# A change to a kernel

A Trainium2 kernel in raw Bass. Each change is traced through the code before it is run; then its result is given, and at the end why.

## The inputs

The reference program's inputs, by name, type and shape:

~~~text
L0_attn_x: float32 [2, 1024, 128]
L0_attn_wq: float32 [16, 64, 128]
L0_attn_wk: float32 [16, 64, 128]
L0_attn_wv: float32 [16, 64, 128]
L0_attn_wo: float32 [128, 1024]
L0_ffn_Wqkv: float32 [6, 128, 3072]
L0_ffn_q_scale: float32 [6, 64]
L0_ffn_k_scale: float32 [6, 64]
L0_ffn_Wo: float32 [6, 1024, 128]
L0_ffn_ln_g: float32 [6, 128]
L0_ffn_ln_b: float32 [6, 128]
L0_ffn_W1: float32 [6, 128, 682]
L0_ffn_b1: float32 [6, 682]
L0_ffn_W2: float32 [6, 341, 128]
L0_ffn_b2: float32 [6, 128]
L1_attn_norm_w: float32 [128]
L1_attn_Wq: float32 [128, 1024]
L1_attn_Wkv: float32 [128, 2048]
L1_attn_Wo: float32 [1024, 128]
L1_attn_q_gamma: float32 [16, 64]
L1_attn_k_gamma: float32 [16, 64]
L1_ffn_router_w: float32 [16, 128]
L1_ffn_bias: float32 [16]
L1_ffn_gate_w: float32 [16, 128, 128]
L1_ffn_up_w: float32 [16, 128, 128]
L1_ffn_down_w: float32 [16, 128, 128]
L1_ffn_sh_gate_w: float32 [128, 256]
L1_ffn_sh_up_w: float32 [128, 256]
L1_ffn_sh_down_w: float32 [256, 128]
~~~

## The kernel

This version passes the check below. Parts that the changes do not touch are left out, as marked.

~~~python
from contextlib import ExitStack
import numpy as np
import concourse.bass as bass
from concourse import mybir
from concourse.alu_op_type import AluOpType as ALU
F32 = mybir.dt.float32
BF16 = mybir.dt.bfloat16
ACT = mybir.ActivationFunctionType
AX = mybir.AxisListType
P = 128
B, S, D = 2, 1024, 128
N = B * S
NT = N // P
H, DH = 16, 64
PAIRS = H // 2
LAYERS = 6
WIN = 32
FFN_IN = int(D * 4 * 2 / 3)
FFN_PARTS = [(i * P, min(P, FFN_IN - i * P)) for i in range(-(-FFN_IN // P))]
NF = len(FFN_PARTS)
CH = 512
NCH = N // CH
E, F = 16, 128
NE = E + 2
GROUPS, TOP_GROUPS, TOP_K, ROUTE_SCALE = 4, 2, 4, 2.5
LN_EPS = 1e-5
RMS_EPS = float(np.finfo(np.float32).eps)
NEG = -1e30
# ... lines 29 to 35 stand in the diff
    shape[axis] = n
    return a.broadcast_to(shape)
class Chain:
    def __init__(self, engine, sem, start=0):
        self.engine, self.sem, self.start, self.count = engine, sem, start, 0
    def link(self, instruction):
        instruction.then_inc(self.sem, 1)
        self.count += 1
        self.engine.wait_ge(self.sem, self.start + self.count)
def start_semaphores(nc, m, sems):
    with nc.Block() as block:
        @block.gpsimd
        def _(pool):
            for i, sem in enumerate(sems):
                nc.gpsimd.memset(m.scratch[:, i:i + 1], 0.0).then_inc(sem, START)
class Memory:
    pass
def tensors(ctx, nc, prefix):
    def sb(name, shape, dt=F32):
        return ctx.enter_context(nc.sbuf_tensor(prefix + name, shape, dt))
    def ps(name, shape, dt=F32):
        return ctx.enter_context(nc.psum_tensor(prefix + name, shape, dt))
    def sem(name):
        return ctx.enter_context(nc.semaphore(prefix + name))
    return sb, ps, sem
def norm_statistics(nc, dve, link, x, stats, mv, count):
    for t in range(count):
        last = nc.vector.bn_stats(stats[:, t, :], x[:, t, :])
    link(last)
    for t in range(count):
        last = nc.vector.bn_aggr(mv[:, t, :], stats[:, t, :])
    link(last)
def load_and_norm(nc, m, d):
    with ExitStack() as ctx:
        sb, ps, sem = tensors(ctx, nc, "n0_")
# ... lines 71 to 78 left out
        x_in, const_in, pow_in, ready, dchain, rstd_ready, xn_ready, xnT_ps = map(sem, (
            "x_in", "const_in", "pow_in", "ready", "dchain", "rstd_ready", "xn_ready", "xnT_ps"))
        xT_ready, zeros = sem("xT_ready"), sem("zeros")
        block = ctx.enter_context(nc.Block())
        @block.sync
        def _(sp):
            sp.dma_start(m.x[:, :, :], d["x"].rearrange("(t p) d -> p t d", p=P)).then_inc(x_in, 16)
            sp.dma_start(m.ident[:, :], d["ident"]).then_inc(const_in, 16)
# ... lines 87 to 94 left out
        def _(pool):
            nc.gpsimd.memset(m.minus_half[:, :], -0.5).then_inc(ready, 1)
# ... lines 97 to 102 left out
            for b in range(B):
                nc.gpsimd.tensor_tensor(m.rot[:, b * 8:b * 8 + 8, :, :], m.rot_base[:, :, :, :],
                                        spread(m.rot_scale[:, :, :], 1, 8), ALU.mult).then_inc(zeros, 1)
            pool.wait_ge(dchain, 3)
            pool.wait_ge(ready, 1)
            nc.gpsimd.tensor_tensor(rstd[:, :], veps[:, :], m.minus_half[:, 0:NT], ALU.pow).then_inc(rstd_ready, 1)
        @block.vector
        def _(dve):
            chain = Chain(dve, dchain)
# ... lines 112 to 115 left out
            for t in range(NT):
                nc.vector.tensor_scalar(xn[:, t, :], m.x[:, t, :], mv[:, t, 0:1], rstd[:, t:t + 1],
                                        ALU.subtract, ALU.mult).then_inc(xn_ready, 1)
        @block.tensor
        def _(pe):
            pe.wait_ge(const_in, 6 * 16)
            for t in range(NT):
                pe.wait_ge(xn_ready, t + 1)
                nc.tensor.transpose(psT[:, t // 4, (t % 4) * P:(t % 4 + 1) * P], xn[:, t, :],
                                    m.ident[:, :]).then_inc(xnT_ps, 1)
        @block.scalar
        def _(act):
            act.wait_ge(const_in, 6 * 16)
            nc.scalar.activation(m.identb[:, :], m.ident[:, :], ACT.Copy).then_inc(xT_ready, 1)
            nc.scalar.activation(m.causal[:, :], causal[:, :], ACT.Copy).then_inc(xT_ready, 1)
            nc.scalar.activation(m.band[:, :, :], band[:, :, :], ACT.Copy).then_inc(xT_ready, 1)
# ... lines 132 to 137 left out
def causal_attention(nc, m, d):
    TB = S // P
    STEPS = [(b, qi, e) for b in range(B) for qi in range(TB) for e in range(2)]
    NS = len(STEPS)
# ... lines 142 to 148 left out
    with ExitStack() as ctx:
        sb, ps, sem = tensors(ctx, nc, "a0_")
        w = sb("w", [P, 3, P])
        wo = sb("wo", [P, D])
        QT = sb("QT", [P, N])
        KT = sb("KT", [P, N])
        V = sb("V", [P, NT, P])
        prob = sb("prob", [P, 4, S])
        probT = sb("probT", [P, 2, 2, TB, CH])
        OT = sb("OT", [P, CH])
# ... lines 159 to 161 left out
        psS = ps("psS", [P, 2, S])
        psT = ps("psT", [P, 2, BANK])
        psO = ps("psO", [P, BANK])
        psW = ps("psW", [P, BANK])
        names = ("w_in wo_in proj_ps q_ready k_ready v_ready s_ps max_done exp_done dchain norm_done t_ps "
                 "ev_act ev_dve pv_ps ot_ready wo_ps acc_done").split()
        (w_in, wo_in, proj_ps, q_ready, k_ready, v_ready, s_ps, max_done, exp_done, dchain, norm_done, t_ps,
         ev_act, ev_dve, pv_ps, ot_ready, wo_ps, acc_done) = sems = [sem(name) for name in names]
        start_semaphores(nc, m, sems)
        block = ctx.enter_context(nc.Block())
        def bank(n):
            return psS[:, (n % 4) // 2, ((n % 4) % 2) * BANK:((n % 4) % 2 + 1) * BANK]
        @block.sync
        def _(sp):
            with sp.Fori(0, PAIRS) as g:
                sp.wait_ge(proj_ps, START + g * 12)
                sp.dma_start(w[:, :, :], d["a_wqkv"][bass.ds(g, 1)].rearrange("g d x f -> (g d) x f")).then_inc(w_in, 16)
                sp.wait_ge(wo_ps, START + g * CHUNKS)
                sp.dma_start(wo[:, :], d["a_wo"][bass.ds(g, 1)].rearrange("g f d -> (g f) d")).then_inc(wo_in, 16)
        @block.tensor
        def _(pe):
            def scores(g, s):
                b, qi, e = STEPS[s]
                if s >= 2:
                    pe.wait_ge(exp_done, START + g * NS + s - 1)
                keys = (qi + 1) * P
                h = slice(64 * e, 64 * e + 64)
                for k in range(0, keys, BANK):
                    n = min(BANK, keys - k)
                    diagonal = k + n == keys
                    last = nc.tensor.matmul(psS[:, e, k:k + n], QT[h, b * S + qi * P:b * S + (qi + 1) * P],
                                            KT[h, b * S + k:b * S + k + n], start=True, stop=not diagonal)
                    if diagonal:
                        last = nc.tensor.matmul(psS[:, e, keys - P:keys], m.identb[:, :], m.causal[:, :],
                                                start=False, stop=True)
                last.then_inc(s_ps, 1)
            def transposes(g, s):
                pe.wait_ge(norm_done, START + g * NS + s + 1)
                for r in range(first_group[s], first_group[s + 1]):
                    _, k0, n = groups[r]
                    pe.wait_ge(ev_act if r % 2 == 0 else ev_dve, START + g * (NG // 2) + r // 2)
                    for j in range(n):
                        last = nc.tensor.transpose(psT[:, r % 2, j * P:(j + 1) * P],
                                                   prob[:, s % 4, (k0 + j) * P:(k0 + j + 1) * P], m.ident[:, :])
                    last.then_inc(t_ps, 1)
            def values(g, c):
                b, qc = c // 2, c % 2
                done = first_group[PER_CHUNK * (c + 1)]
                pe.wait_ge(ev_act, START + g * (NG // 2) + (done + 1) // 2)
                pe.wait_ge(ev_dve, START + g * (NG // 2) + done // 2)
                pe.wait_ge(ot_ready, START + g * CHUNKS + c)
                kts = 4 * (qc + 1)
                for kt in range(kts):
                    r0 = max(0, kt - 4 * qc) * P
                    for e in range(2):
                        last = nc.tensor.matmul(psO[64 * e:64 * e + 64, r0:CH], V[:, b * TB + kt, 64 * e:64 * e + 64],
                                                probT[:, c % 2, e, kt, r0:CH], start=kt == 0, stop=kt == kts - 1)
                last.then_inc(pv_ps, 1)
            def project(g, c):
                pe.wait_ge(ot_ready, START + g * CHUNKS + c + 1)
                pe.wait_ge(acc_done, START + g * CHUNKS + c)
                if c == 0:
                    pe.wait_ge(wo_in, START + (g + 1) * 16)
                nc.tensor.matmul(psW[:, :], wo[:, :], OT[:, :], start=True, stop=True).then_inc(wo_ps, 1)
# ... lines 226 to 299 left out
        def _(dve):
            def add_out(g, c):
                b, qc = c // 2, c % 2
                dve.wait_ge(wo_ps, START + g * CHUNKS + c + 1)
                cols = slice(b * S + qc * CH, b * S + (qc + 1) * CH)
                nc.vector.tensor_tensor(m.branchT[:, cols], m.branchT[:, cols], psW[:, :], ALU.add)\
                    .then_inc(acc_done, 1)
# ... lines 307 to 331 left out
def windowed_layers(nc, m, d):
    with ExitStack() as ctx:
        sb, ps, sem = tensors(ctx, nc, "b_")
# ... lines 335 to 340 left out
        k.KT = sb("KT", [P, 2, PAIRS, WIN + P])
# ... lines 342 to 363 left out
class WindowAttention:
# ... lines 365 to 368 left out
    def __init__(self, ctx, nc, k):
        sb, ps, sem = tensors(ctx, nc, "ba_")
        self.sems = [sem(name) for name in self.NAMES]
# ... lines 372 to 376 left out
    def emit(self, nc, m, d, k, layer):
        with ExitStack() as ctx:
            sb, ps, _ = tensors(ctx, nc, "bt_")
            W = H * DH
            xs = sb("xs", [P, 2, P])
            sq = sb("sq", [P, 2, W])
            t1 = sb("t1", [P, 2, W])
            t2 = sb("t2", [P, 2, W])
            ss = sb("ss", [P, 2, H])
            rn = sb("rn", [P, 2, H])
            hat = sb("hat", [P, 2, 2, W])
            QT = sb("QT", [P, PAIRS, P])
            win = sb("win", [P, 2, P // WIN, PAIRS * DH])
            sc = sb("sc", [P, W])
            prob = sb("prob", [P, PAIRS, 2, 2 * WIN])
# ... lines 392 to 396 left out
            OT = sb("OT", [P, PAIRS, P])
# ... lines 398 to 406 left out
            def turn(n, u, what, last):
# ... lines 408 to 410 left out
                half = (u + i) % 2
# ... lines 412 to 438 left out
            def _(pe):
                def project(n, u, what):
                    ps_, third, done = {"v": (psA, 2, s.v_ps), "k": (psB, 1, s.k_ps), "q": (psA, 0, s.q_ps)}[what]
                    if what == "v":
                        pe.wait_ge(s.xs_ready, START + layer * (NT + 1) + n + 1)
                        pe.wait_ge(s.sq_done, START + 2 * (base + n))
                        pe.wait_ge(s.rot_done, START + 2 * (base + n))
                    if what == "q":
                        pe.wait_ge(s.v_ready, START + base + n + 1)
                    for e in range(2):
                        last = nc.tensor.matmul(ps_[:, e * BANK:(e + 1) * BANK], xs[:, u, :],
                                                k.w_qkv[:, third * W + e * BANK:third * W + (e + 1) * BANK],
                                                start=True, stop=True)
                    last.then_inc(done, 1)
                def take_turn(n, u, what, last):
                    number, half, i, order = turn(n, u, what, last)
# ... lines 455 to 467 left out
                def scores(n, u):
# ... lines 469 to 487 left out
                def values(n, u):
                    pe.wait_ge(s.win_in[u], START + (base + n - u) * 80 + 160)
                    pe.wait_ge(s.sub_done, START + base + n + 1)
                    nc.tensor.matmul(psD[:, 0:1], m.identb[:, :], m.identb[:, 0:1], start=True, stop=True)
                    for hp in range(PAIRS):
                        for e in range(2):
                            for w in range(P // WIN):
                                c = e * BANK + hp * DH
                                last = nc.tensor.matmul(
                                    psD[WIN * w:WIN * (w + 1), c:c + DH],
                                    probT[64 * e:64 * e + 64, hp, WIN * w:WIN * (w + 1)],
                                    win[64 * e:64 * e + 64, u, w, hp * DH:(hp + 1) * DH],
                                    start=True, stop=True)
                    last.then_inc(s.o_ps, 1)
# ... lines 502 to 547 left out
            def _(act):
# ... lines 549 to 566 left out
                def turn_out(n, u, what, last, dst):
                    number, half, i, order = turn(n, u, what, last)
                    copy_out(number, half, dst)
                def exponential(n):
                    act.wait_ge(s.sub_done, START + base + n + 1)
                    act.wait_ge(s.sum_done, START + base + n)
                    nc.scalar.activation(prob[:, :, :, :].rearrange("p h e j -> p e h j"),
                                         sc[:, :].rearrange("p (e h j) -> p e h j", e=2, j=2 * WIN), ACT.Exp,
                                         scale=QK_SCALE)\
                        .then_inc(s.exp_done, 1)
# ... lines 577 to 609 left out
            def _(dve):
# ... lines 611 to 630 left out
                def norms(n, what, link):
                    x = {"k": 0, "q": 1}[what]
                    link(n, nc.vector.tensor_reduce(ss[:, x, :], sq[:, x, :].rearrange("p (h f) -> p h f", f=DH), AX.X, ALU.add))
                    nc.vector.tensor_scalar(ss[:, x, :], ss[:, x, :], 1e-24, None, ALU.max).then_inc(s.ss_done, 1)
# ... lines 635 to 639 left out
                def subtract_maximum(n, link):
                    dve.wait_ge(s.s_ps, START + base + n + 1)
                    scores = psD[:, :].rearrange("p (h j) -> p h j", j=2 * WIN)
# ... lines 643 to 646 left out
                def iteration(n, u, projecting, last):
                    counts = [0]
                    before = 5 + CPT * n - (2 if last else 0)
                    def link(_, ins):
                        ins.then_inc(s.dchain, 1)
                        counts[0] += 1
                        dve.wait_ge(s.dchain, START + layer * (CPT * NT) + before + counts[0])
# ... lines 654 to 673 left out
                    number, half, _, _ = turn(n, u, "w", last)
# ... lines 675 to 723 left out
class GatedFfn:
    NAMES = "xs_ready f_ps stat_done rstd_done xn_ready b_ps xnT_ready ga_ps gelu_done h_done y_ps y_done rot_done dchain".split()
    def __init__(self, ctx, nc, k):
        sb, ps, sem = tensors(ctx, nc, "bf_")
        self.sems = [sem(name) for name in self.NAMES]
        (self.xs_ready, self.f_ps, self.stat_done, self.rstd_done, self.xn_ready, self.b_ps, self.xnT_ready,
         self.ga_ps, self.gelu_done, self.h_done, self.y_ps, self.y_done, self.rot_done, self.dchain) = self.sems
    def emit(self, nc, m, d, k, layer):
        with ExitStack() as ctx:
# ... lines 733 to 816 left out
            def _(dve):
                def shift(c):
                    first = c * CH + 1
# ... lines 820 to 824 left out
                def norm(c):
                    chain = Chain(dve, s.dchain, START + layer * (2 * NCH) + 2 * c)
# ... lines 827 to 835 left out
                    nc.vector.tensor_tensor(veps[:, :], veps[:, :], mv[:, :, 1], ALU.add).then_inc(s.stat_done, 1)
# ... lines 837 to 847 left out
                for c in range(NCH):
# ... lines 849 to 852 left out
                    for i, (f0, width) in enumerate(FFN_PARTS):
                        n = c * NF + i
                        dve.wait_ge(s.gelu_done, START + g0 + n + 1)
                        nc.vector.scalar_tensor_tensor(out=h[0:width, c % 2, i, :], in0=psG[0:width, n % 2, 0, :],
                                                       scalar=k.cols[0:width, 3 + i:4 + i], in1=gel[0:width, n % 2, :],
                                                       op0=ALU.add, op1=ALU.mult).then_inc(s.h_done, 1)
                    dve.wait_ge(s.y_ps, START + c0 + c + 1)
                    cols = slice(1 + c * CH, 1 + (c + 1) * CH)
                    nc.vector.scalar_tensor_tensor(out=m.xa[:, cols], in0=psY[:, c % 2, :], scalar=b2,
                                                   in1=m.xb[:, cols], op0=ALU.add, op1=ALU.add).then_inc(s.y_done, 1)
            @block.gpsimd
            def _(pool):
                pool.wait_ge(k.ffn_in, START + (layer + 1) * 64)
                for b in range(B):
                    nc.gpsimd.tensor_tensor(m.rot[:, b * 8:b * 8 + 8, :, :], m.rot_base[:, :, :, :],
                                            spread(m.rot_scale[:, :, :], 1, 8), ALU.mult).then_inc(s.rot_done, 1)
# ... lines 869 to 872 left out
def second_norm(nc, m, d):
    with ExitStack() as ctx:
        sb, ps, sem = tensors(ctx, nc, "n1_")
# ... lines 876 to 903 left out
        psL = ps("psL", [P, NT, E])
        names = "in_ dchain x_ps x_ready stat_done pow_done xn_ready n_ps n_ready logits_ps score_done".split()
        in_, dchain, x_ps, x_ready, stat_done, pow_done, xn_ready, n_ps, n_ready, logits_ps, score_done = map(sem, names)
# ... lines 907 to 917 left out
        def _(pe):
            pe.wait_ge(dchain, 1)
            for t in range(NT):
                nc.tensor.transpose(psX[:, t // 4, (t % 4) * P:(t % 4 + 1) * P],
                                    m.branchT[:, t * P:(t + 1) * P], m.ident[:, :]).then_inc(x_ps, 1)
# ... lines 923 to 937 left out
        def _(act):
            act.wait_ge(in_, 64)
            for i in range(2 * NCH):
                act.wait_ge(n_ps, i + 1)
                cols = slice((i % NCH) * CH, (i % NCH + 1) * CH)
                if i < NCH:
                    nc.scalar.activation(m.xnT[:, cols], psN[:, i % 2, :], ACT.Copy).then_inc(n_ready, 1)
# ... lines 945 to 948 left out
            nc.scalar.activation(score[:, :, :], psL[:, :, :], ACT.Sigmoid).then_inc(score_done, 1)
        @block.gpsimd
        def _(pool):
            for i, out in enumerate((rstd, rrms)):
                pool.wait_ge(stat_done, i + 1)
                nc.gpsimd.tensor_tensor(out[:, :], eps_sum[:, :], m.minus_half[:, 0:NT], ALU.pow).then_inc(pow_done, 1)
        @block.vector
        def _(dve):
            chain = Chain(dve, dchain)
            v = nc.vector
            chain.link(v.tensor_tensor(m.branchT[:, :], m.branchT[:, :], m.xa[:, 1:1 + N], ALU.add))
            for c in range(NCH):
                dve.wait_ge(x_ps, T4 * (c + 1))
                tiles = slice(T4 * c, T4 * (c + 1))
# ... lines 963 to 966 left out
            v.tensor_scalar(eps_sum[:, :], mv[:, :, 1], LN_EPS, None, ALU.add).then_inc(stat_done, 1)
# ... lines 968 to 975 left out
            v.tensor_scalar(eps_sum[:, :], ms[:, :], 1.0 / D, RMS_EPS, ALU.mult, ALU.add).then_inc(stat_done, 1)
            dve.wait_ge(pow_done, 2)
            v.tensor_tensor(xr[:, :, :], xn[:, :, :], spread(rrms[:, :], 2, D), ALU.mult).then_inc(xn_ready, 1)
# ... lines 979 to 1004 left out
            flat = gsel[:, :, :].rearrange("p t g -> p (t g)"), gout[:, :, :].rearrange("p t g -> p (t g)")
            chain.link(v.tensor_tensor(by_group, s[:, :, :].rearrange("p t (g c) -> p (t g) c", g=GROUPS),
                                       spread(flat[0], 2, E // GROUPS), ALU.mult))
            chain.link(v.tensor_tensor(by_group, by_group, spread(flat[1], 2, E // GROUPS), ALU.add))
            ranks(masked[:, :, :], E)
            chain.link(v.tensor_scalar(masked[:, :, :], rank[:, :].rearrange("p (t i) -> p t i", i=E), float(TOP_K),
                                       None, ALU.is_lt))
            chain.link(v.tensor_tensor(masked[:, :, :], masked[:, :, :], score[:, :, :], ALU.mult))
            chain.link(v.tensor_reduce(wsum[:, :], masked[:, :, :], AX.X, ALU.add))
            chain.link(v.tensor_scalar(wsum[:, :], wsum[:, :], 1e-20, None, ALU.add))
            chain.link(v.reciprocal(wsum[:, :], wsum[:, :]))
            chain.link(v.tensor_scalar(wsum[:, :], wsum[:, :], ROUTE_SCALE, None, ALU.mult))
            v.tensor_tensor(m.combine[:, 0:E, :].rearrange("p e t -> p t e"), masked[:, :, :],
                            spread(wsum[:, :], 2, E), ALU.mult)
            v.memset(m.combine[:, E:NE, :], 1.0)
def capped_attention(nc, m, d):
    TB = S // P
    NS = B * TB * 2
# ... lines 1023 to 1030 stand in the diff
        raw = sb("raw", [P, NT, 3 * P])
        sq = sb("sq", [P, 4, 2 * P])
        ss = sb("ss", [P, NT, 4])
# ... lines 1034 to 1040 stand in the diff
        OT = sb("OT", [P, S])
        psS = ps("psS", [P, 2, S])
        psO = ps("psO", [P, S])
        psL = ps("psL", [P, BANK])
        psW = ps("psW", [P, BANK])
# ... lines 1046 to 1073 stand in the diff
                                            KT[h, b * S + kt * P:b * S + (kt + 1) * P],
                                            QT[h, b * S + c * BANK:b * S + (c + 1) * BANK], start=True, stop=True)
                last.then_inc(st_ps, 1)
            def values(g, j):
                b, kt = j // TB, j % TB
                pe.wait_ge(exp_done, START + g * NS + 2 * j + 2)
                if kt == 0:
                    pe.wait_ge(ot_ready, START + g * 2 * B + 2 * b)
                for c in range(2):
                    for e in range(2):
                        last = nc.tensor.matmul(psO[64 * e:64 * e + 64, c * BANK:(c + 1) * BANK],
                                                raw[:, b * TB + kt, 2 * P + 64 * e:2 * P + 64 * e + 64],
                                                prob[:, (2 * j + e) % 4, c * BANK:(c + 1) * BANK],
# ... lines 1087 to 1247 stand in the diff
        w_gu = sb("w_gu", [D, 2, 2, F])
        w_down = sb("w_down", [F, 2, D])
        weight = sb("weight", [P, 2, NT])
        sg = sb("sg", [F, 2, CH])
        hT = sb("hT", [F, 2, CH])
        psG = ps("psG", [P, 2, BANK])
        psU = ps("psU", [P, 2, BANK])
        psY = ps("psY", [P, 2, BANK])
        names = "w_in_even w_in_odd gu_ps silu_done h_done y_ps y_done weight_done out_done".split()
        w_in_even, w_in_odd, gu_ps, silu_done, h_done, y_ps, y_done, weight_done, out_done = sems = [sem(name) for name in names]
        start_semaphores(nc, m, sems)
        w_in = (w_in_even, w_in_odd)
        block = ctx.enter_context(nc.Block())
        PER = 2 * NCH
        @block.sync
        def _(sp):
            def load(i, u):
                e = 2 * i + u
                sp.dma_start(w_gu[:, u, :, :], d["e_gate_up"][bass.ds(e, 1)].rearrange("e d x f -> (e d) x f"))\
                    .then_inc(w_in[u], 16)
                sp.dma_start(w_down[:, u, :], d["e_down"][bass.ds(e, 1)].rearrange("e f d -> (e f) d"))\
                    .then_inc(w_in[u], 16)
# ... lines 1270 to 1281 left out
        def _(pe):
            def gate_up(i, c):
                u = c // NCH
                if c % NCH == 0:
                    pe.wait_ge(w_in[u], START + (i + 1) * 32)
# ... lines 1287 to 1312 left out
        def _(dve):
            v = nc.vector
            def add(i, c):
# ... lines 1316 to 1322 left out
            with dve.Fori(0, NE // 2) as i:
# ... lines 1324 to 1328 left out
                for c in range(PER):
# ... lines 1330 to 1332 left out
                    v.tensor_tensor(hT[:, c % 2, :], psU[:, c % 2, :], sg[:, c % 2, :], ALU.mult).then_inc(h_done, 1)
# ... lines 1334 to 1337 left out
    sb, _, _ = tensors(ctx, nc, "")
# ... lines 1339 to 1344 left out
    m.ident = sb("ident", [P, P])
# ... lines 1346 to 1349 left out
    m.ones = sb("ones", [P, P])
    m.minus_half = sb("minus_half", [P, 4 * NT])
# ... lines 1352 to 1354 left out
    m.xrT = m.xb[:, 1:]
# ... lines 1356 to 1358 left out
def shape_constants():
# ... lines 1360 to 1371 left out
    half = np.arange(0, DH, 2, dtype=np.float32)
# ... lines 1373 to 1377 left out
    scale = base[None, :].astype(np.float64) ** power[:, None]
# ... lines 1379 to 1387 left out
def laid_out(i):
    f = {k: np.asarray(v) for k, v in i.items()}
    def pairs(w):
        return w.reshape(D, PAIRS, P).transpose(1, 0, 2)
    a = {"x": f["L0_attn_x"].reshape(N, D)}
    qkv = [f[f"L0_attn_w{n}"].reshape(PAIRS, P, D).transpose(0, 2, 1) for n in "qkv"]
    a["a_wqkv"] = np.stack(qkv, axis=2)
    a["a_wo"] = f["L0_attn_wo"].reshape(D, PAIRS, P).transpose(1, 2, 0)
    def again(w):
        return np.concatenate([w, w[:1]])
    def swapped(s):
        return np.concatenate([s[:, DH // 2:], s[:, :DH // 2]], axis=1)
    qs, ks = f["L0_ffn_q_scale"], f["L0_ffn_k_scale"]
    a["rot_scale"] = again(np.stack([qs, swapped(qs), ks, swapped(ks)], axis=1))
    w = f["L0_ffn_Wqkv"].reshape(LAYERS, D, 3, PAIRS, 2, DH).transpose(0, 1, 2, 4, 3, 5)
    a["b_wqkv"] = again(w.reshape(LAYERS, D, 3 * H * DH))
    a["b_wo"] = again(f["L0_ffn_Wo"].reshape(LAYERS, PAIRS, P, D).transpose(0, 2, 1, 3))
    a["b_w1"] = f["L0_ffn_W1"]
    pad = NF * P - FFN_IN
    a["b_w2"] = np.pad(f["L0_ffn_W2"], ((0, 0), (0, pad), (0, 0))).reshape(LAYERS, NF, P, D).transpose(0, 2, 1, 3)
    b1 = np.pad(f["L0_ffn_b1"].reshape(LAYERS, 2, FFN_IN), ((0, 0), (0, 0), (0, pad))).reshape(LAYERS, 2 * NF, P)
# ... lines 1409 to 1418 stand in the diff
        return w.reshape(D, 2, F).transpose(1, 0, 2)
    a["e_gate_up"] = np.stack([np.concatenate([f["L1_ffn_gate_w"], halves(f["L1_ffn_sh_gate_w"])]),
                               np.concatenate([f["L1_ffn_up_w"], halves(f["L1_ffn_sh_up_w"])])], axis=2)
    a["e_down"] = np.concatenate([f["L1_ffn_down_w"], f["L1_ffn_sh_down_w"].reshape(2, F, D)])
    a.update(shape_constants())
    return {k: np.ascontiguousarray(v) for k, v in a.items()}
def build(nc, d, out):
    with ExitStack() as ctx:
        m = persistent(ctx, nc)
        load_and_norm(nc, m, d)
        causal_attention(nc, m, d)
        windowed_layers(nc, m, d)
        second_norm(nc, m, d)
        capped_attention(nc, m, d)
        experts(nc, m, d, out)
def kernel(**inputs):
    import concourse.bacc as bacc
    from concourse.bass_utils import run_bass_kernel_spmd
# ... lines 1437 to 1444 left out
~~~

## The check

Each version is built for the chip and then run in the instruction-level simulator with its race detector on. The run must end, and the outputs must be finite and agree with the reference within bounds. A version can fail by a data race, a semaphore race, a deadlock, NaN or inf, wrong values, a read of memory that it has not written, or a refusal by the build. The simulator fills memory that was never written with NaN and refuses most reads of bytes that still belong to an earlier tile. The race detector takes semaphore waits and drains, with what follows from them, as order. Queue order serves between TensorE's matmuls and transposes, except in the row-tile case below; on another engine it does not order a compute instruction's write after an earlier compute instruction's read, whatever the distance. It also counts as data races, when nothing orders them, two engines on one PSUM bank and 32-partition quadrant, reads included; two matmuls from different row tiles of one tiling mode into one bank and quadrant; and two Pool instructions in which different Q7 cores both read or both write the same 16 partitions, the cores being counted from each operand's start partition. A wait on an engine's compute instruction covers its earlier compute instructions. Most reads of SBUF or PSUM bytes last written under another tensor's name are refused, padding included.

## Change 1, to the kernel above

~~~diff
--- before.py
+++ after.py
@@ -29,7 +29,7 @@
 QK_SCALE = 8.0
 SOFTCLAMP = 50.0
 BANK = 512
-START = 1
+START = 4
 def spread(ap, axis, n):
     a = ap.unsqueeze(axis)
     shape = list(a.shape)
@@ -1023,8 +1023,8 @@
     NJ = NS // 2
     with ExitStack() as ctx:
         sb, ps, sem = tensors(ctx, nc, "c_")
-        gamma = sb("gamma", [P, PAIRS, 2])
-        factor = sb("factor", [P, PAIRS, 2])
+        gamma = sb("gamma", [P, PAIRS + 1, 2])
+        factor = sb("factor", [P, PAIRS + 1, 2])
         fac = sb("fac", [P, 2])
         w = sb("w", [P, 3 * P])
         wo = sb("wo", [P, D])
@@ -1034,7 +1034,7 @@
         rn = sb("rn", [P, NT, 4])
         QT = sb("QT", [P, N])
         KT = sb("KT", [P, N])
-        th = sb("th", [P, 3, S])
+        th = sb("th", [P, 4, S])
         prob = sb("prob", [P, 4, S])
         acc = sb("acc", [P, 2, S])
         rec = sb("rec", [P, 2, BANK])
@@ -1046,28 +1046,36 @@
         names = ("g_in w_in wo_in proj_ps raw_ready ss_done rn_done hat_done h_ps q_ready k_ready st_ps tanh_done "
                  "exp_done acc_done pv_ps sum_ps rec_done ot_ready wo_ps add_done dchain factor_done").split()
         (g_in, w_in, wo_in, proj_ps, raw_ready, ss_done, rn_done, hat_done, h_ps, q_ready, k_ready, st_ps, tanh_done,
-         exp_done, acc_done, pv_ps, sum_ps, rec_done, ot_ready, wo_ps, add_done, dchain, factor_done) = sems = [sem(name) for name in names]
+         exp_done, acc_done, pv_ps, sum_ps, rec_done, ot_ready, wo_ps, add_done, dchain, factor_done) = sems = \
+            [sem(name) for name in names]
         start_semaphores(nc, m, sems)
         block = ctx.enter_context(nc.Block())
-        def bank(n):
-            return psS[:, n // 2, (n % 2) * BANK:(n % 2 + 1) * BANK]
+        def prepared(g, b):
+            return 2 * g + 1 + b, (1 - b) * TB
+        EARLY = {2: [0], 3: [3], 4: [6]}
+        LATE = {2: [1, 2], 3: [4, 5], 4: [7]}
         @block.sync
         def _(sp):
             sp.dma_start(gamma[:, :, :], d["c_gamma"].rearrange("a p x -> p a x")).then_inc(g_in, 16)
+            sp.dma_start(w[:, :], d["c_wqkv"][0].rearrange("d x f -> d (x f)")).then_inc(w_in, 16)
             with sp.Fori(0, PAIRS) as g:
-                sp.wait_ge(proj_ps, START + g * NT)
-                sp.dma_start(w[:, :], d["c_wqkv"][bass.ds(g, 1)].rearrange("g d x f -> (g d) (x f)")).then_inc(w_in, 16)
                 sp.wait_ge(wo_ps, START + g * 2 * B)
                 sp.dma_start(wo[:, :], d["c_wo"][bass.ds(g, 1)].rearrange("g f d -> (g f) d")).then_inc(wo_in, 16)
+                sp.wait_ge(proj_ps, START + (g + 1) * NT)
+                sp.dma_start(w[:, :], d["c_wqkv"][bass.ds(g + 1, 1)].rearrange("g d x f -> (g d) (x f)"))\
+                    .then_inc(w_in, 16)
             sp.wait_ge(g_in, START + 16)
-            sp.wait_ge(w_in, START + PAIRS * 16)
+            sp.wait_ge(w_in, START + (PAIRS + 1) * 16)
             sp.wait_ge(wo_in, START + PAIRS * 16)
         @block.tensor
         def _(pe):
             def scores(g, s):
-                b, kt, e = s // (2 * TB), s // 2 % TB, s % 2
-                if s >= 2:
-                    pe.wait_ge(tanh_done, START + g * NS + s - 1)
+                b, kt, e = s % NS // (2 * TB), s // 2 % TB, s % 2
+                if s % (2 * TB) == 0:
+                    half = 2 * g + s // (2 * TB)
+                    pe.wait_ge(q_ready, START + 2 * half + 2)
+                    pe.wait_ge(k_ready, START + 2 * half + 1)
+                pe.wait_ge(tanh_done, START + g * NS + s - 1)
                 h = slice(64 * e, 64 * e + 64)
                 for c in range(2):
                     last = nc.tensor.matmul(psS[:, e, c * BANK:(c + 1) * BANK],
@@ -1087,161 +1095,222 @@
                                                 start=kt == 0, stop=kt == TB - 1)
                 last.then_inc(pv_ps, 1)
             def sums(g, b):
+                half, _ = prepared(g, b)
+                pe.wait_ge(k_ready, START + 2 * half + 2)
                 pe.wait_ge(acc_done, START + g * NS + (b + 1) * 2 * TB)
-                for c in range(2):
-                    pe.wait_ge(rec_done, START + g * 2 * B + 2 * b + c)
-                    if c == 0:
-                        pe.wait_ge(add_done, START + g * 2 * B + 2 * b)
+                for c, out in enumerate((psL, psW)):
                     for e in range(2):
-                        last = nc.tensor.matmul(psL[64 * e:64 * e + 64, :], m.ones[:, 0:64],
+                        last = nc.tensor.matmul(out[64 * e:64 * e + 64, :], m.ones[:, 0:64],
                                                 acc[:, e, c * BANK:(c + 1) * BANK], start=True, stop=True)
                     last.then_inc(sum_ps, 1)
-            def project(g, b):
-                pe.wait_ge(ot_ready, START + g * 2 * B + 2 * b + 2)
-                pe.wait_ge(add_done, START + g * 2 * B + 2 * b)
+            def project_out(g, b):
                 if b == 0:
                     pe.wait_ge(wo_in, START + (g + 1) * 16)
-                for c, out in enumerate((psW, psL)):
+                for c, out in enumerate((psL, psW)):
+                    pe.wait_ge(ot_ready, START + g * 2 * B + 2 * b + c + 1)
                     for t in range(4):
                         last = nc.tensor.matmul(out[:, t * P:(t + 1) * P], OT[:, (4 * c + t) * P:(4 * c + t + 1) * P],
                                                 wo[:, :], start=True, stop=True)
                     last.then_inc(wo_ps, 1)
-            def transposes(g, i):
-                pe.wait_ge(hat_done, START + g * NCH + i + 1)
-                if i >= 1:
-                    pe.wait_ge(q_ready, START + g * NCH + i)
-                    pe.wait_ge(k_ready, START + g * NCH + i)
+            def project_in(g, b, t):
+                half, first = prepared(g, b)
+                if t == 0:
+                    pe.wait_ge(k_ready, START + 2 * half)
+                    pe.wait_ge(add_done, START + 2 * (half - 1))
+                    if b == 1:
+                        pe.wait_ge(w_in, START + (g + 2) * 16)
+                if t >= 2:
+                    pe.wait_ge(raw_ready, START + TB * half + t - 1)
+                nc.tensor.matmul((psW, psL)[t % 2][:, 0:3 * P], m.xrT[:, (first + t) * P:(first + t + 1) * P], w[:, :],
+                                 start=True, stop=True).then_inc(proj_ps, 1)
+            def transposes(g, b, i, x):
+                half, first = prepared(g, b)
+                pe.wait_ge(hat_done, START + 2 * half + i + 1)
+                if i == 1:
+                    pe.wait_ge((q_ready, k_ready)[x], START + 2 * half + 1)
+                for t in range(4):
+                    last = nc.tensor.transpose((psW, psL)[x][:, t * P:(t + 1) * P],
+                                               raw[:, first + 4 * i + t, x * P:(x + 1) * P], m.ident[:, :])
+                last.then_inc(h_ps, 1)
+            for t in range(TB):
+                project_in(-1, 1, t)
+            for i in range(2):
                 for x in range(2):
-                    for t in range(4):
-                        last = nc.tensor.transpose(bank(2 + x)[:, t * P:(t + 1) * P],
-                                                   raw[:, 4 * i + t, x * P:(x + 1) * P], m.ident[:, :])
-                    last.then_inc(h_ps, 1)
+                    transposes(-1, 1, i, x)
+            scores(0, 0)
+            scores(0, 1)
             with pe.Fori(0, PAIRS) as g:
-                pe.wait_ge(w_in, START + (g + 1) * 16)
-                pe.wait_ge(tanh_done, START + g * NS)
-                for t in range(NT):
-                    if t >= 2:
-                        pe.wait_ge(raw_ready, START + g * NT + t - 1)
-                    nc.tensor.matmul(bank(t % 2)[:, 0:3 * P], m.xrT[:, t * P:(t + 1) * P], w[:, :],
-                                     start=True, stop=True).then_inc(proj_ps, 1)
-                    if t >= 7 and t % 4 == 3:
-                        transposes(g, t // 4 - 1)
-                transposes(g, NCH - 1)
-                pe.wait_ge(q_ready, START + (g + 1) * NCH)
-                pe.wait_ge(k_ready, START + (g + 1) * NCH)
-                scores(g, 0)
-                scores(g, 1)
                 for j in range(NJ):
-                    if j + 1 < NJ:
-                        scores(g, 2 * j + 2)
-                        scores(g, 2 * j + 3)
-                    values(g, j)
-                    if j % TB == TB - 1:
-                        sums(g, j // TB)
-                    if j % TB == 0 and j > 0:
-                        project(g, j // TB - 1)
-                project(g, B - 1)
+                    b, kt = j // TB, j % TB
+                    scores(g, 2 * j + 2)
+                    for t in EARLY.get(kt, []):
+                        project_in(g, b, t)
+                    if kt == TB - 2:
+                        transposes(g, b, 1, 0)
+                    if kt >= 1:
+                        values(g, j - 1)
+                    scores(g, 2 * j + 3)
+                    for t in LATE.get(kt, []):
+                        project_in(g, b, t)
+                    if kt == TB - 3:
+                        transposes(g, b, 0, 0)
+                        transposes(g, b, 0, 1)
+                    if kt == TB - 2:
+                        transposes(g, b, 1, 1)
+                    if kt == TB - 1:
+                        sums(g, b)
+                        values(g, j)
+                        project_out(g, b)
         @block.scalar
         def _(act):
-            act.wait_ge(factor_done, START + 1)
+            def tanh(g, s):
+                act.wait_ge(st_ps, START + g * NS + s + 1)
+                act.wait_ge(exp_done, START + g * NS + s - 3)
+                nc.scalar.activation(th[:, s % 4, :], psS[:, s % 2, :], ACT.Tanh, scale=1.0 / SOFTCLAMP)\
+                    .then_inc(tanh_done, 1)
+            def exponential(g, s):
+                act.wait_ge(tanh_done, START + g * NS + s + 1)
+                act.wait_ge(pv_ps, START + g * NJ + (s - 4) // 2 + 1)
+                act.wait_ge(acc_done, START + g * NS + s - 3)
+                nc.scalar.activation(prob[:, s % 4, :], th[:, s % 4, :], ACT.Exp,
+                                     scale=SOFTCLAMP * DH ** -0.5).then_inc(exp_done, 1)
+            def raw_out(g, b, t):
+                half, first = prepared(g, b)
+                act.wait_ge(proj_ps, START + TB * half + t + 1)
+                nc.scalar.activation(raw[:, first + t, :], (psW, psL)[t % 2][:, 0:3 * P], ACT.Copy)\
+                    .then_inc(raw_ready, 1)
+            def q_out(g, b, i):
+                half, first = prepared(g, b)
+                if i == 0 and b == 1:
+                    act.wait_ge(factor_done, START + g + 3)
+                act.wait_ge(h_ps, START + 4 * half + (1, 3)[i])
+                nc.scalar.activation(QT[:, (first + 4 * i) * P:(first + 4 * i + 4) * P], psW[:, :], ACT.Copy,
+                                     scale=fac[:, 0:1]).then_inc(q_ready, 1)
+            for t in range(TB):
+                raw_out(-1, 1, t)
+            q_out(-1, 1, 0)
+            q_out(-1, 1, 1)
+            tanh(0, 0)
+            tanh(0, 1)
+            exponential(0, 0)
             with act.Fori(0, PAIRS) as g:
-                def q_out(i):
-                    act.wait_ge(h_ps, START + g * 2 * NCH + 2 * i + 1)
-                    if i == 0:
-                        act.wait_ge(factor_done, START + g + 2)
-                    nc.scalar.activation(QT[:, i * CH:(i + 1) * CH], bank(2), ACT.Copy, scale=fac[:, 0:1])\
-                        .then_inc(q_ready, 1)
-                for t in range(NT):
-                    act.wait_ge(proj_ps, START + g * NT + t + 1)
-                    nc.scalar.activation(raw[:, t, :], bank(t % 2)[:, 0:3 * P], ACT.Copy).then_inc(raw_ready, 1)
-                    if t >= 9 and t % 4 == 1:
-                        q_out(t // 4 - 2)
-                q_out(NCH - 2)
-                q_out(NCH - 1)
-                for s in range(NS + 1):
-                    if s < NS:
-                        act.wait_ge(st_ps, START + g * NS + s + 1)
-                        if s >= 3:
-                            act.wait_ge(exp_done, START + g * NS + s - 2)
-                        else:
-                            act.wait_ge(exp_done, START + g * NS)
-                        nc.scalar.activation(th[:, s % 3, :], psS[:, s % 2, :], ACT.Tanh, scale=1.0 / SOFTCLAMP)\
-                            .then_inc(tanh_done, 1)
-                    if s >= 1:
-                        act.wait_ge(tanh_done, START + g * NS + s)
-                        if s >= 5:
-                            act.wait_ge(pv_ps, START + g * NJ + (s - 5) // 2 + 1)
-                            act.wait_ge(acc_done, START + g * NS + s - 4)
-                        nc.scalar.activation(prob[:, (s - 1) % 4, :], th[:, (s - 1) % 3, :], ACT.Exp,
-                                             scale=SOFTCLAMP * DH ** -0.5).then_inc(exp_done, 1)
+                for j in range(NJ):
+                    b, kt = j // TB, j % TB
+                    if kt == TB - 2:
+                        q_out(g, b, 0)
+                    tanh(g, 2 * j + 2)
+                    exponential(g, 2 * j + 1)
+                    for t in EARLY.get(kt, []):
+                        raw_out(g, b, t)
+                    if kt == TB - 2:
+                        q_out(g, b, 1)
+                    tanh(g, 2 * j + 3)
+                    exponential(g, 2 * j + 2)
+                    for t in LATE.get(kt, []):
+                        raw_out(g, b, t)
         @block.gpsimd
         def _(pool):
+            def norms(g, b, i):
+                half, first = prepared(g, b)
+                pool.wait_ge(ss_done, START + 2 * half + i + 1)
+                tiles = slice(first + 4 * i, first + 4 * i + 4)
+                nc.gpsimd.tensor_tensor(rn[:, tiles, :], ss[:, tiles, :],
+                                        m.minus_half[:, 0:16].rearrange("p (t h) -> p t h", h=4), ALU.pow)\
+                    .then_inc(rn_done, 1)
+            for i in range(2):
+                norms(-1, 1, i)
             with pool.Fori(0, PAIRS) as g:
-                for i in range(NCH):
-                    pool.wait_ge(ss_done, START + g * NCH + i + 1)
-                    tiles = slice(4 * i, 4 * i + 4)
-                    nc.gpsimd.tensor_tensor(rn[:, tiles, :], ss[:, tiles, :],
-                                            m.minus_half[:, 0:16].rearrange("p (t h) -> p t h", h=4), ALU.pow)\
-                        .then_inc(rn_done, 1)
+                for b in range(B):
+                    for i in range(2):
+                        norms(g, b, i)
         @block.vector
         def _(dve):
             v = nc.vector
+            def squares(g, b, i):
+                half, first = prepared(g, b)
+                chain = Chain(dve, dchain, START + 4 * half + 2 * i)
+                tiles = slice(first + 4 * i, first + 4 * i + 4)
+                dve.wait_ge(raw_ready, START + TB * half + 4 * i + 4)
+                qk = raw[:, tiles, 0:2 * P]
+                chain.link(v.tensor_tensor(sq[:, :, :], qk, qk, ALU.mult))
+                chain.link(v.tensor_reduce(ss[:, tiles, :], sq[:, :, :].rearrange("p t (h f) -> p t h f", f=DH),
+                                           AX.X, ALU.add))
+                v.tensor_scalar(ss[:, tiles, :], ss[:, tiles, :], 1e-24, None, ALU.max).then_inc(ss_done, 1)
+            def normed(g, b, i):
+                half, first = prepared(g, b)
+                tiles = slice(first + 4 * i, first + 4 * i + 4)
+                dve.wait_ge(rn_done, START + 2 * half + i + 1)
+                heads = raw[:, tiles, 0:2 * P].rearrange("p t (h f) -> p t h f", f=DH)
+                v.tensor_tensor(heads, heads, spread(rn[:, tiles, :], 3, DH), ALU.mult).then_inc(hat_done, 1)
+            def factors(g):
+                dve.wait_ge(q_ready, START + 4 * (g + 1))
+                v.tensor_copy(fac[:, :], factor[:, bass.ds(g + 1, 1), :].rearrange("p g x -> p (g x)"))\
+                    .then_inc(factor_done, 1)
+            def k_out(g, b, i):
+                half, first = prepared(g, b)
+                if i == 0 and b == 1:
+                    dve.wait_ge(factor_done, START + g + 3)
+                dve.wait_ge(h_ps, START + 4 * half + (2, 4)[i])
+                v.tensor_scalar(KT[:, (first + 4 * i) * P:(first + 4 * i + 4) * P], psL[:, :], fac[:, 1:2], None,
+                                ALU.mult).then_inc(k_ready, 1)
+            def accumulate(g, s):
+                kt, e = s // 2 % TB, s % 2
+                dve.wait_ge(exp_done, START + g * NS + s + 1)
+                if kt == 0:
+                    dve.wait_ge(sum_ps, START + g * 2 * B + s // (2 * TB) * 2)
+                    v.tensor_copy(acc[:, e, :], prob[:, s % 4, :]).then_inc(acc_done, 1)
+                else:
+                    dve.wait_ge(acc_done, START + g * NS + s - 1)
+                    v.tensor_tensor(acc[:, e, :], acc[:, e, :], prob[:, s % 4, :], ALU.add).then_inc(acc_done, 1)
+            def divide(g, b):
+                first = START + g * 2 * B + 2 * b
+                for c, sums in enumerate((psL, psW)):
+                    dve.wait_ge(sum_ps, first + c + 1)
+                    v.reciprocal(rec[:, c, :], sums[:, :]).then_inc(rec_done, 1)
+                dve.wait_ge(wo_ps, first)
+                dve.wait_ge(pv_ps, START + g * NJ + (b + 1) * TB)
+                for c in range(2):
+                    dve.wait_ge(rec_done, first + c + 1)
+                    v.tensor_tensor(OT[:, c * BANK:(c + 1) * BANK], psO[:, c * BANK:(c + 1) * BANK],
+                                    rec[:, c, :], ALU.mult).then_inc(ot_ready, 1)
+            def add_out(g, b):
+                for c, out in enumerate((psL, psW)):
+                    dve.wait_ge(wo_ps, START + g * 2 * B + 2 * b + c + 1)
+                    tiles = slice(b * TB + 4 * c, b * TB + 4 * c + 4)
+                    v.tensor_tensor(m.x[:, tiles, :], m.x[:, tiles, :],
+                                    out[:, :].rearrange("p (t f) -> p t f", f=D), ALU.add).then_inc(add_done, 1)
             dve.wait_ge(g_in, START + 16)
             v.tensor_scalar(factor[:, :, :], gamma[:, :, :], 1.0, DH ** 0.5, ALU.add, ALU.mult).then_inc(factor_done, 1)
             dve.wait_ge(factor_done, START + 1)
+            v.tensor_copy(fac[:, :], factor[:, 0, :]).then_inc(factor_done, 1)
+            for i in range(2):
+                squares(-1, 1, i)
+            for i in range(2):
+                normed(-1, 1, i)
+            for i in range(2):
+                k_out(-1, 1, i)
+            accumulate(0, 0)
             with dve.Fori(0, PAIRS) as g:
-                chain = Chain(dve, dchain, START + g * (2 * NCH))
-                def k_out(i):
-                    dve.wait_ge(h_ps, START + g * 2 * NCH + 2 * i + 2)
-                    if i == 0:
-                        dve.wait_ge(factor_done, START + g + 2)
-                    v.tensor_scalar(KT[:, i * CH:(i + 1) * CH], bank(3), fac[:, 1:2], None, ALU.mult)\
-                        .then_inc(k_ready, 1)
-                v.tensor_copy(fac[:, :], factor[:, bass.ds(g, 1), :].rearrange("p g x -> p (g x)"))\
-                    .then_inc(factor_done, 1)
-                for i in range(NCH):
-                    tiles = slice(4 * i, 4 * i + 4)
-                    dve.wait_ge(raw_ready, START + g * NT + 4 * i + 4)
-                    qk = raw[:, tiles, 0:2 * P]
-                    chain.link(v.tensor_tensor(sq[:, :, :], qk, qk, ALU.mult))
-                    chain.link(v.tensor_reduce(ss[:, tiles, :], sq[:, :, :].rearrange("p t (h f) -> p t h f", f=DH),
-                                               AX.X, ALU.add))
-                    v.tensor_scalar(ss[:, tiles, :], ss[:, tiles, :], 1e-24, None, ALU.max).then_inc(ss_done, 1)
-                    if i >= 2:
-                        k_out(i - 2)
-                    dve.wait_ge(rn_done, START + g * NCH + i + 1)
-                    heads = qk.rearrange("p t (h f) -> p t h f", f=DH)
-                    v.tensor_tensor(heads, heads, spread(rn[:, tiles, :], 3, DH), ALU.mult).then_inc(hat_done, 1)
-                k_out(NCH - 2)
-                k_out(NCH - 1)
-                def add_out(b):
-                    for c, out in enumerate((psW, psL)):
-                        dve.wait_ge(wo_ps, START + g * 2 * B + 2 * b + c + 1)
-                        tiles = slice(b * TB + 4 * c, b * TB + 4 * c + 4)
-                        v.tensor_tensor(m.x[:, tiles, :], m.x[:, tiles, :],
-                                        out[:, :].rearrange("p (t f) -> p t f", f=D), ALU.add).then_inc(add_done, 1)
-                for s in range(NS):
-                    b, kt, e = s // (2 * TB), s // 2 % TB, s % 2
-                    dve.wait_ge(exp_done, START + g * NS + s + 1)
-                    if kt == 0:
-                        dve.wait_ge(sum_ps, START + g * 2 * B + 2 * b)
-                        v.tensor_copy(acc[:, e, :], prob[:, s % 4, :]).then_inc(acc_done, 1)
-                    else:
-                        dve.wait_ge(acc_done, START + g * NS + s - 1)
-                        v.tensor_tensor(acc[:, e, :], acc[:, e, :], prob[:, s % 4, :], ALU.add).then_inc(acc_done, 1)
-                    if s % (2 * TB) == 2 * TB - 1:
-                        for c in range(2):
-                            dve.wait_ge(sum_ps, START + g * 2 * B + 2 * b + c + 1)
-                            v.reciprocal(rec[:, c, :], psL[:, :]).then_inc(rec_done, 1)
-                            dve.wait_ge(rec_done, START + g * 2 * B + 2 * b + c + 1)
-                            if c == 0:
-                                dve.wait_ge(wo_ps, START + g * 2 * B + 2 * b)
-                                dve.wait_ge(pv_ps, START + g * NJ + (b + 1) * TB)
-                            v.tensor_tensor(OT[:, c * BANK:(c + 1) * BANK], psO[:, c * BANK:(c + 1) * BANK],
-                                            rec[:, c, :], ALU.mult).then_inc(ot_ready, 1)
-                    if s % (2 * TB) == 1 and s > 2 * TB:
-                        add_out(b - 1)
-                add_out(B - 1)
+                for j in range(NJ):
+                    b, kt = j // TB, j % TB
+                    if kt == 4:
+                        squares(g, b, 0)
+                    if kt == 5:
+                        normed(g, b, 0)
+                        squares(g, b, 1)
+                    if kt == 6:
+                        normed(g, b, 1)
+                        k_out(g, b, 0)
+                    if kt == 7:
+                        k_out(g, b, 1)
+                    accumulate(g, 2 * j + 1)
+                    if kt == TB - 1:
+                        divide(g, b)
+                    accumulate(g, 2 * j + 2)
+                    if kt == TB - 1:
+                        add_out(g, b)
+                    if j == TB:
+                        factors(g)
 def experts(nc, m, d, out):
     with ExitStack() as ctx:
         sb, ps, sem = tensors(ctx, nc, "e_")
@@ -1409,10 +1478,11 @@
     a["b_cols"] = np.concatenate([f["L0_ffn_ln_g"][:, None], f["L0_ffn_ln_b"][:, None], f["L0_ffn_b2"][:, None], b1],
                                  axis=1).transpose(0, 2, 1)
     q, (k, v) = f["L1_attn_Wq"], np.split(f["L1_attn_Wkv"], 2, axis=1)
-    a["c_wqkv"] = np.stack([pairs(q), pairs(k), pairs(v)], axis=2)
+    a["c_wqkv"] = again(np.stack([pairs(q), pairs(k), pairs(v)], axis=2))
     a["c_wo"] = f["L1_attn_Wo"].reshape(PAIRS, P, D)
     a["c_norm_w"] = f["L1_attn_norm_w"].reshape(D, 1)
-    a["c_gamma"] = np.stack([f["L1_attn_q_gamma"].reshape(PAIRS, P), f["L1_attn_k_gamma"].reshape(PAIRS, P)], axis=2)
+    a["c_gamma"] = again(np.stack([f["L1_attn_q_gamma"].reshape(PAIRS, P), f["L1_attn_k_gamma"].reshape(PAIRS, P)],
+                                  axis=2))
     a["router_w"] = f["L1_ffn_router_w"].T
     a["router_bias"] = f["L1_ffn_bias"]
     def halves(w):
~~~

### Trace

1. The hunks, in order.
- `START` goes from 1 to 4; it is the initial value given by `start_semaphores`.
- `gamma` and `factor` get 9 rows; `th` goes from 3 to 4 slots.
- `bank()` is gone; `prepared`, `EARLY` and `LATE` are new. `w` gets a first load before the loop and one reload per trip.
- PE: the projections, transposes and sums of the next half now use psW and psL inside the attention loop. Scores for s = 32 and 33 belong to the next pair.
- ACT, Pool and DVE are reordered to match, with prologues on g = -1.
- Host: `c_wqkv` and `c_gamma` get a ninth entry through `again`.

2. Constants. TB = 8, NS = 32, NJ = 16, NT = 16. `prepared(-1,1)` is half 0 with first tile 0; `prepared(g,0)` is half 2g+1, first tile 8; `prepared(g,1)` is half 2g+2, first tile 0. The lowest waits are `START + g * NS + s - 3` at s = 0, which is 1, and `START + 2 * (half - 1)` at half 0, which is 2. None is negative, which is what START = 4 provides. The printed START waits elsewhere are relative to START.

3. Space. `th` grows by 4096 bytes and the small tiles by 8 each; the persistent total cannot be formed. PSUM is psS 4 banks, psO 2, psL 1, psW 1: eight.

4. DMA of `w`. The first load brings w_in to START+16, and `project_in(-1,1,0)` waits for START+(−1+2)·16, the same. In trip g, SP waits for proj_ps START+16(g+1). The PE has made 8 (prologue) + 16g + 8 increments after `project_in(g,0,7)`, so all readers of pair g are done. Trip 7 loads row 8, which `again` supplies. `wo` is reloaded at wo_ps START+4g, after the previous pair's `project_out`. Both close.

5. Scores. `scores(g,s)` waits for tanh_done of s−2, so psS[e] is free. At s = 16 it asks half 2g+1 for both q_outs and the first k_out. Does kt ≥ 4 see the second k_out? `sums(g,0)` waits for `k_ready, START + 2 * half + 2` before those scores. For half 0, `project_in(0,0,0)` at kt = 2 waits for k_ready START+2, ahead of scores(0,8). Closed.

6. ACT slots. `th[s % 4]` is rewritten after exp(s−4). `prob[s % 4]` is rewritten after pv_ps of pair (s−4)//2 and acc_done of s−4. With s = 1, g = 1: pv_ps START+16−1, the pair j = 14 of the previous trip, which is right.

7. `fac`. `factors(g)` at j = 8 waits for q_ready START+4(g+1), covering ACT's reads. DVE's own reads in `k_out(g,0,1)` need a completion too, since the queue does not order a write after a read. `sums(g,0)` waits for that k_ready and `add_out(g,0)` waits for wo_ps, both before `factors`. factor_done is then 2+(g+1), which is `START + g + 3`. Closed.

8. psW and psL between phases. `project_in` t = 0 waits for the previous add_out. Projection t ≥ 2 waits for raw_ready 8·half+t−1, meaning raw_out(t−2) is complete. Before `sums`, the scores wait covers q_out reads of psW and the k_ready wait covers psL. `project_out` waits for ot_ready, behind both reciprocals on DVE. These close.

9. The remaining handover is from the projections to the transposes. Projection t = 7 writes psL, and `raw_out(g,b,7)` reads psL on ACT. `transposes(g, b, 0, 1)` then writes psL. What orders that write after the read? Its wait is `pe.wait_ge(hat_done, START + 2 * half + i + 1)` with i = 0; the second wait is only for i = 1.

10. The order on ACT at kt = 4 (take b = 0, j = 4): tanh(10), exp(9), raw_out(6), tanh(11), exp(10), raw_out(7). `LATE` 4 is [7], so this read is the last instruction of the trip. An order therefore needs a wait on raw_ready 8, tanh(12) or something later.

11. The DVE side of hat_done. At kt = 4: squares(0), which waits for raw_ready 8·half+4; accumulate(9); accumulate(10), which waits for exp(10). At kt = 5: `normed(g, b, 0)` first, waiting for rn_done 2·half+1. Pool's `norms` waits only for ss_done of squares(0). `squares(g, b, 1)`, which waits for raw_ready 8·half+8, comes after `normed(g, b, 0)`. So that hat_done covers ACT up to exp(10), not raw_out(7).

12. The PE's own waits up to the write. Projection 7 waits for raw_ready 8·half+6, raw_out(5). At kt = 5: scores(12) waits for tanh_done 11 (tanh 10); values(4) waits for exp_done 10 (exp 9); scores(13) waits for tanh_done 12 (tanh 11). No transitive route passes raw_out(7). Does psW suffer likewise? Its last reader raw_out(6) stands before tanh(11), so scores(13) covers it.

13. So the `transposes(g,b,0,1)` write and the raw_out(7) read of psL, all four quadrants, have no order. By timing ACT may well read first, as normed(0) takes a while, but the detector goes by waits. The Trainium skill's page "PSUM — Partial Sum Buffer" says that TensorE writing and ScalarE reading one bank and quadrant together raises `PSUM_COLLISION`. The PE queue order does not help against ACT.

14. Prologue: DVE runs squares(0), squares(1), normed(0), so hat_done there implies raw_ready 8. The gap first appears in trip g = 0, b = 0.

15. Deadlock check at kt = 6 and 7. ACT's q_out(0) needs h_ps 1, issued at kt = 5. PE transposes(1,0) need q_ready 1 and hat_done 2, the latter from `normed(g, b, 1)` at the top of DVE's kt = 6. transposes(1,1) need k_out(0), whose h_ps 2 exists. q_out(1) needs h_ps 3. sums needs k_out(1) and accumulate(15), with exp(15) fed by tanh(15). No cycle is found, so execution reaches the gap.

16. `raw` reuse: V tiles 8..15 of the old pair are read by values issued before the projection that raw_out waits on. acc is rewritten after sum_ps at 4g+2 and 4g+4. Both close.

17. Weighing: counts, space and liveness hold. The single fault is the psL handover, present in every schedule of waits from the first trip. The forecast is a data race on the psL bank between TensorE's transpose and ScalarE's copy.

Verdict before the run: it fails with a data race (chance of passing: 6 in 100).

### Result

The version failed with a data race.

~~~text
PsumBankConflict: PSUM bank conflict (core 0): PE WRITE(c_psL) and the earlier Activation READ(c_psL) both use PSUM bank 6, partitions 0-31, and nothing orders them: the earlier instruction is Activation instruction #1853 and engine PE is only synchronized with Activation instructions through #1852.
Prior Instruction I-5261 : ACT Activation wait:S[c_proj_ps]>=R[Activation_tmp_5258] out=[dt.float32@c_raw_set+5760:[[6144, 128], [1, 384]]] in=[dt.float32@c_psL_set:[[512, 128], [1, 384]], 0, 1, 0] func=ActivationFunctionType.Copy  update:S[c_raw_ready]++1
Current Instruction I-4774 :  PE Matmult wait:S[c_hat_done]>=R[PE_tmp_4766] out=[dt.float32@c_psL_set:[[512, 128], [1, 128]]] in=[dt.float32@ident_set:[[128, 128], [1, 128]], dt.float32@c_raw_set+3200:[[6144, 128], [1, 128]]] start_tensor_calc=True stop_tensor_calc=True is_transpose=True tile_size=(128, 128) tile_position=(0, 0) 
~~~

## Trying a fix

Step 13 names this fault. Activation #1853, writing `c_raw` at 5760 (tile 15), is `raw_out(g, 0, 7)`; the PE transpose of offset 3200 (tile 8, x = 1) is ordered only through #1852. A repair can make that `c_psL` write wait for half's eighth raw_ready.

~~~diff
--- before.py
+++ after.py
@@ -1129,4 +1129,6 @@
                 if i == 1:
                     pe.wait_ge((q_ready, k_ready)[x], START + 2 * half + 1)
+                elif x == 1:
+                    pe.wait_ge(raw_ready, START + TB * (half + 1))
                 for t in range(4):
                     last = nc.tensor.transpose((psW, psL)[x][:, t * P:(t + 1) * P],
~~~

Eight raw_ready increments per half make `START + TB * (half + 1)` exactly `raw_out(g, b, 7)`, so the psL read ends before the transpose writes. That copy follows exp(10) on ACT and needs only projection 7 and `values` of pair 3, both earlier on PE, so no cycle arises. The psW twin is covered by scores(13). Counts and space stay unchanged; the remaining risk is a later fault that the stop hid. Chance of passing: 88 in 100.

The patched version passed the check.

The pass confirms that the fault is cured and that no second one that the check can find hid behind it; the patched version was not run on a chip. The added wait reaches exactly the copy before the write. On DVE, `normed(g, b, 0)` after `squares(g, b, 1)` would serve too. The forecast's "needs only projection 7 and `values` of pair 3" is false: exp(10) also waits for DVE's accumulate(6) through `acc_done`. That instruction stands at j = 2 on DVE, so the conclusion that no cycle arises holds.

## Why change 1 failed

The rule is in the check and in the Trainium skill's page "PSUM — Partial Sum Buffer": a TensorE write and a ScalarE access on one bank and quadrant at once collide, and the read mostly returns wrong data. Before the change, projections used `bank(t % 2)` and transposes `bank(2 + x)`, so they shared no bank. After it both use `psW` and `psL`, and no wait put the first write of `transposes(g, b, 0, 1)` after the read in `raw_out(g, b, 7)`. On a chip the copy could come out wrong whenever the two overlap; whether they would overlap was not run.

The trace in hindsight. The trace's forecast was right. Steps 9 to 13 decided it: step 11 finds the gap of one instruction, and step 12 rules out the PE's other waits.

Step 1 has one slip: "projections, transposes and sums of the next half". `sums(g, b)` waits for `acc_done` of b itself, so the sums belong to the current half; nothing rests on it. Step 10 calls the read in `raw_out(7)` the last instruction of the trip. It is the last of j = 4 on ACT, and the trip goes on to j = 15; the forecast does not rest on this either.

The pass settles the liveness question of step 15 and shows that the space of step 3, whose total was left unformed, suffices.

To carry over. When a PSUM bank passes from one phase of a software pipeline to another, find the last access of the old phase on each other engine that used the same quadrants. Then check that the new writer's waits reach that very instruction or a later one of its engine, not only the one before it.
